# A change to a kernel

A Trainium2 kernel in raw Bass. Each change is traced through the code before it is run; then its result is given, and at the end why.

## The inputs

The reference program's inputs, by name, type and shape:

~~~text
x: float32 [64, 128, 512]
adj: float32 [64, 128, 128]
L0_gnn_n2e_q_w: float32 [512, 512]
L0_gnn_n2e_q_b: float32 [512]
L0_gnn_n2e_k_w: float32 [512, 512]
L0_gnn_n2e_k_b: float32 [512]
L0_gnn_n2e_v_w: float32 [512, 512]
L0_gnn_n2e_v_b: float32 [512]
L0_gnn_e2n_q_w: float32 [512, 512]
L0_gnn_e2n_q_b: float32 [512]
L0_gnn_e2n_k_w: float32 [512, 512]
L0_gnn_e2n_k_b: float32 [512]
L0_gnn_e2n_v_w: float32 [512, 512]
L0_gnn_e2n_v_b: float32 [512]
L0_gnn_norm1_g: float32 [512]
L0_gnn_norm1_b: float32 [512]
L0_gnn_norm2_g: float32 [512]
L0_gnn_norm2_b: float32 [512]
L0_gnn_norm3_g: float32 [512]
L0_gnn_norm3_b: float32 [512]
L0_gnn_ffn_w1: float32 [2048, 512]
L0_gnn_ffn_b1: float32 [2048]
L0_gnn_ffn_w2: float32 [512, 2048]
L0_gnn_ffn_b2: float32 [512]
~~~

## The kernel

This version passes the check below. Parts that the changes do not touch are left out, as marked.

~~~python
from contextlib import ExitStack
import concourse.bass as bass
from concourse import mybir
P = 128
D = 512
C = D // P
B = 64
T = B * P
GB = 4
GT = GB * P
NG = B // GB
H = 8
# ... lines 13 to 16 left out
EPS = 1e-5
# ... lines 18 to 36 left out
NORM_TILES = {"dve_scratch": [P, 2 + GB], "moments": [P, GB, 2], "spread": [P, GB], "rstd": [P, GB]}
def wait(engine, semaphore, value):
    if isinstance(value, int) and value <= 0:
        return
    engine.wait_ge(semaphore, value)
# ... lines 42 to 51 left out
def over_groups(engine, body, start=0):
# ... lines 53 to 61 left out
class Shared:
    def __init__(self, nc, ctx):
        def sb(n, shape, dtype=F32):
            return ctx.enter_context(nc.sbuf_tensor(n, shape, dtype))
        def sem(n):
            return ctx.enter_context(nc.semaphore(n))
        self.weight_hi = {w: sb(f"weight_{w}_hi", [P, C, D], F32R) for w in "vkq"}
        self.weight_lo = {w: sb(f"weight_{w}_lo", [P, C, D], F32R) for w in "vkq"}
        self.source_raw = sb("source_raw", [P, C, GT])
# ... lines 71 to 73 left out
        self.gain_row = sb("gain_row", [P, D])
        self.shift_row = sb("shift_row", [P, D])
        self.normed = sb("normed", [P, GB, D])
        self.turned = sb("turned", [P, 2, C, P])
        self.half = sb("minus_half", [P, GB])
# ... lines 79 to 85 left out
        self.proj_bank, self.score_bank = (
            [ctx.enter_context(nc.psum_tensor(f"{n}{i}", [P, 512], F32)) for i in range(count)]
            for n, count in (("proj", PROJ_BANKS), ("score", 2)))
        self.source_in, self.source_hi_ready, self.source_ready = sem("source_in"), sem("source_hi_ready"), sem("source_ready")
        self.bias_row_in, self.norm_in = sem("bias_row_in"), sem("norm_in")
        self.turned_out = [sem("turned_out0"), sem("turned_out1")]
class FeedForwardWeights:
    def __init__(self, nc, ctx, m, w1, w2, b1):
        with ExitStack() as reused:
            def sb(n, shape, dtype=F32R):
                return reused.enter_context(nc.sbuf_tensor(n, shape, dtype))
# ... lines 97 to 104 left out
        first, second, third = ((m.weight_hi[w], m.weight_lo[w]) for w in "vkq")
# ... lines 106 to 122 left out
    def load(self, sp, n):
        wait(sp, self.ready, n - 1)
        half = self.raw[:, 2 * (n % 2):2 * (n % 2) + 2, :]
        sp.dma_start(half, self.pieces[n][0]).then_inc(self.arrived[n % 2], 16)
    def high(self, act, n):
        act.wait_ge(self.arrived[n % 2], 16 * (n // 2 + 1))
        half = self.raw[:, 2 * (n % 2):2 * (n % 2) + 2, :]
        self.nc.scalar.copy(self.pieces[n][1], half).then_inc(self.hi_ready, 1)
    def low(self, dve, n):
        _, hi, lo = self.pieces[n]
        dve.wait_ge(self.hi_ready, n + 1)
        half = self.raw[:, 2 * (n % 2):2 * (n % 2) + 2, :]
        self.nc.vector.tensor_tensor(lo, half, hi.bitcast(F32), ALU.subtract).then_inc(self.ready, 1)
def attention_passes(nc, ctx, m, block, passes, feed_forward, nodes_features, residual, identity_in):
    last_group = 2 * NG
    def starts(group):
        return isinstance(group, int) and group == 0
    def ends(group):
        return isinstance(group, int) and group == last_group
    def opens(group):
        return isinstance(group, int) and group % NG == 0 and group < last_group
    def below(group, count):
        return isinstance(group, int) and group < count
    def at(group, value):
        return isinstance(group, int) and group == value
    def over_passes(engine, body):
        for n in range(2):
            def neighbours(group, parity):
                if isinstance(group, int):
                    body(group, parity, (group - 1) // NG, n, (group + 1) // NG)
                else:
                    body(group, parity, n, n, n)
            over_groups(engine, neighbours, n * NG)
# ... lines 156 to 158 left out
    def sem(n):
        return ctx.enter_context(nc.semaphore(f"att_{n}"))
    def bank(n):
        return ctx.enter_context(nc.psum_tensor(f"att_{n}", [P, 512], F32))
    wh, wl, source_raw, source_hi, source_lo = m.weight_hi, m.weight_lo, m.source_raw, m.source_hi, m.source_lo
    bias_v, turned, half = m.bias_row, m.turned, m.half
# ... lines 165 to 172 left out
    dve_scratch, moments, spread, rstd = (small[n] for n in NORM_TILES)
    with ExitStack() as early:
        weight_raw = {w: sb(f"weight_{w}_raw", [P, C, D], F32, early) for w in "vkq"}
    with ExitStack() as reused:
        query_raw = sb("query_raw", [P, C, GT], F32, reused)
        query_hi = sb("query_hi", [P, C, GT], F32R, reused)
        query_lo = sb("query_lo", [P, C, GT], F32R, reused)
        q_hi = sb("q_hi", [P, GT], F32R, reused)
        q_lo = sb("q_lo", [P, GT], F32R, reused)
        k_hi = sb("k_hi", [P, 2, GT], F32R, reused)
        k_lo = sb("k_lo", [P, 2, GT], F32R, reused)
# ... lines 184 to 191 left out
        pt_lo = sb("pt_lo", [P, UNIT, P], F16, reused)
        tokens = sb("tokens", [P, GB, D], F32, reused)
        even_sum = sb("even_sum", [P, GB, D], F32, reused)
    total = [even_sum, m.normed]
    weights_in = {w: sem(f"weight_{w}_in") for w in "vkq"}
    constants_in, query_in, adj_in = sem("constants_in"), sem("query_in"), sem("adj_in")
# ... lines 198 to 203 stand in the diff
    key_half_ready = sem("key_half_ready")
    projected, proj_hi_ready, proj_split = sem("projected"), sem("proj_hi_ready"), sem("proj_split")
    v_middle_ready, values_ready = sem("v_middle_ready"), sem("values_ready")
    mask_ready = sem("mask_ready")
    scored, masked, exped = sem("scored"), sem("masked"), sem("exped")
    p_hi_ready, p_lo_ready, hi_turned, lo_turned = sem("p_hi_ready"), sem("p_lo_ready"), sem("hi_turned"), sem("lo_turned")
    weighed, inverted = sem("weighed"), sem("inverted")
    biased, summed, stats_ready, moments_ready = sem("biased"), sem("summed"), sem("stats_ready"), sem("moments_ready")
    spread_ready, rstd_ready = sem("spread_ready"), sem("rstd_ready")
    centred = sem("centred")
    turned_ready, turned_copied = sem("turned_ready"), sem("turned_copied")
    turned_out = m.turned_out
    tokens_out = sem("tokens_out")
    source_view = [f.rearrange("(c p) t -> p c t", p=P) for f in (passes[0]["source"], passes[1]["source"], nodes_features)]
    query_view = passes[1]["query_source"].rearrange("(c p) t -> p c t", p=P)
    residual_view = residual.rearrange("(b p) d -> p b d", p=P)
    out_view = [p["out_features"].rearrange("(c p) t -> p c t", p=P) for p in passes]
    out_tokens_view = passes[1]["out_tokens"].rearrange("(b p) d -> p b d", p=P)
# ... lines 222 to 227 left out
    def pass_of(group, own):
        return group // NG if isinstance(group, int) else own
    def pair(data, u):
        return data[:, :, u * P:(u + 1) * P]
    def weight_in(sp, n, w):
        sp.dma_start(weight_raw[w][:], passes[n]["w" + w].rearrange("(c p) n -> p c n", p=P)).then_inc(weights_in[w], 16)
    def value_bias_in(sp, n):
        sp.dma_start(bias_v[:], row(passes[n]["bv"])).then_inc(bias_v_in, 16)
    def load_source(sp, g, own):
        sp.wait_ge(source_ready, C * g)
        n = pass_of(g, own)
        if n >= 1:
            for s in turned_out:
                sp.wait_ge(s, 32 * (g - NG + 1))
        sp.dma_start(source_raw[:], source_view[n][:, :, bass.ds((g - n * NG) * GT, GT)]).then_inc(source_in, 16)
    def load_tokens(sp, g, own, u):
        wait(sp, summed, C * (g - 1) + u + 1)
        n = pass_of(g, own)
        sp.dma_start(pair(tokens, u), residual_view[:, bass.ds((g - n * NG) * GB, GB), u * P:(u + 1) * P]).then_inc(tokens_in[u], 16)
    def turn_probabilities(sp, n):
        wait(sp, weighed, n)
# ... lines 249 to 255 left out
    def store_turned(sp, g, own, b):
        sp.wait_ge(turned_copied, GB * g + b + 1)
        n = pass_of(g, own)
        sp.dma_start(out_view[n][:, :, bass.ds((g - n * NG) * GT + b * P, P)], turned[:, b % 2]).then_inc(turned_out[b % 2], 16)
    def store_tokens(sp, g, parity):
        sp.wait_ge(centred, GB * g + GB)
        sp.sem_inc(sp_steps, 1)
# ... lines 263 to 270 stand in the diff
                           (bias_q[1][:], passes[1]["bq"]), (bias_k[1][:], passes[1]["bk"]),
                           (gain_column[0][:], passes[0]["gain"]), (shift_column[0][:], passes[0]["shift"]),
                           (gain_column[1][:], passes[1]["gain"]), (shift_column[1][:], passes[1]["shift"])):
            sp.dma_start(tile, data).then_inc(constants_in, 16)
        sp.dma_start(adj[:], passes[0]["adjacency"][:, 0:GB, :]).then_inc(adj_in, 16)
        load_source(sp, 1, 0)
        value_bias_in(sp, 0)
        load_tokens(sp, 0, 0, 0)
        def body(g, parity, before, own, after):
            if ends(g):
# ... lines 281 to 285 left out
            if not at(g, last_group - 1):
                following = g + 1 - after * NG
                sp.wait_ge(mask_ready, g + 1)
                sp.dma_start(adj[:], passes[after]["adjacency"][:, bass.ds(following * GB, GB), :]).then_inc(adj_in, 16)
            if starts(g):
                sp.wait_ge(weight_lo, 3 * C)
                for w in "vkq":
                    weight_in(sp, 1, w)
            if own == 1 and after == 1:
                sp.wait_ge(query_ready, C * (g + 1 - NG))
                sp.dma_start(query_raw[:], query_view[:, :, bass.ds((g + 1 - NG) * GT, GT)]).then_inc(query_in, 16)
            if after == 2:
                sp.wait_ge(query_ready, C * NG)
# ... lines 299 to 309 left out
            if not starts(g):
                store_turned(sp, g - 1, before, 0)
            if own != after and after == 1:
                sp.wait_ge(weight_lo, 4 * C)
                sp.dma_start(query_raw[:], query_view[:, :, 0:GT]).then_inc(query_in, 16)
                sp.wait_ge(biased, C * NG)
# ... lines 316 to 318 left out
            if not starts(g):
                store_turned(sp, g - 1, before, 1)
            turn_probabilities(sp, C * g + 2)
            if not starts(g):
                store_turned(sp, g - 1, before, 2)
                if before == 1:
# ... lines 325 to 329 left out
    def copy_turned(act, g, own, b):
        own = pass_of(g, own)
        act.wait_ge(turned_ready, GB * g + b + 1)
        wait(act, turned_out[b % 2], 16 * (2 * g + b // 2))
        for c in range(C):
            last = nc.scalar.activation(turned[:, b % 2, c, :], turn_bank[:, c * P:(c + 1) * P], ACT.Identity,
                                        bias=shift_column[own][:, c:c + 1], scale=gain_column[own][:, c:c + 1])
# ... lines 337 to 350 stand in the diff
        def value_high(g, parity, b):
            n = value_place(g, b)
            act.wait_ge(projected, n + 1)
            nc.scalar.copy(v_part[parity][0][:, b, :], value_bank(g, b)[:]).then_inc(proj_hi_ready, 1)
        def key_high(g, own, u):
            act.wait_ge(projected, key_place(g, u) + 1)
# ... lines 357 to 368 left out
        def probabilities_high(n, h):
            if h == 0:
                wait(act, hi_turned, 16 * n)
            act.wait_ge(exped, UNIT * n + 4 * h + 4)
            nc.scalar.copy(p_hi[:, 4 * h:4 * h + 4, :], probs[:, 4 * h:4 * h + 4, :]).then_inc(p_hi_ready, 1)
        def split_queries(g):
            act.wait_ge(query_in, 16 * (g - NG) + 16)
            if opens(g):
                act.wait_ge(weight_lo, 6 * C)
            for c in range(C):
# ... lines 379 to 385 stand in the diff
            n = C * g + u
            exponentials(n, u % 2, h)
        def body(g, parity, before, own, after):
            if ends(g):
                n = C * g - 1
                for h in range(2):
# ... lines 392 to 396 left out
            for u in range(C):
# ... lines 398 to 420 left out
                if u == 2 and not starts(g):
                    copy_turned(act, g - 1, before, 0)
                    copy_turned(act, g - 1, before, 1)
                if u == 3:
                    if own == 1 and after == 1:
                        split_queries(g + 1)
                    if not starts(g):
                        copy_turned(act, g - 1, before, 2)
                    if at(g, last_group - 1):
                        copy_turned(act, g - 1, before, 3)
# ... lines 431 to 439 left out
    def inverse_spread(pool, g):
        pool_gate(pool, moments_ready, GB * g + GB, pool_scratch)
        nc.gpsimd.tensor_scalar(spread[:], moments[:, :, 1], EPS, None, ALU.add).then_inc(spread_ready, 1)
        pool.wait_ge(spread_ready, g + 1)
        nc.gpsimd.tensor_tensor(rstd[:], spread[:], half[:], ALU.pow).then_inc(rstd_ready, 1)
    @block.gpsimd
    def _(pool):
        nc.gpsimd.memset(half[:], -0.5).then_inc(zeroed, 1)
        nc.gpsimd.memset(pool_scratch[:], 0.0).then_inc(zeroed, 1)
        pool.wait_ge(zeroed, 6)
        def value_low(g, parity, b):
# ... lines 451 to 453 left out
            nc.gpsimd.tensor_tensor(v_part[parity][2][:, b, :], v_rest[:, b % 2, :], v_part[parity][1][:, b, :],
                                    ALU.subtract).then_inc(values_ready, 1)
        def split_queries(g):
            for c in range(C):
                pool.wait_ge(query_hi_ready, C * (g - NG) + c + 1)
                nc.gpsimd.tensor_tensor(query_lo[:, c, :], query_raw[:, c, :], query_hi[:, c, :].bitcast(F32),
                                        ALU.subtract).then_inc(query_ready, 1)
        def split_source(g, parity, chunks):
            for c in chunks:
                pool.wait_ge(source_hi_ready, C * g + C + c + 1)
                nc.gpsimd.tensor_tensor(source_lo[1 - parity][:, c, :], source_raw[:, c, :],
                                        source_hi[1 - parity][:, c, :].bitcast(F32), ALU.subtract).then_inc(source_ready, 1)
        def add_bias(g, u):
            pool.wait_ge(tokens_in[u], 16 * g + 16)
            nc.gpsimd.tensor_tensor(pair(tokens, u), pair(tokens, u),
                                    bias_v[:, u * P:(u + 1) * P].rearrange("p (o d) -> p o d", o=1).to_broadcast([P, GB, P]),
                                    ALU.add).then_inc(biased, 1)
# ... lines 471 to 473 left out
        def body(g, parity, before, own, after):
            if ends(g):
# ... lines 476 to 482 left out
            if not starts(g):
                inverse_spread(pool, g - 1)
# ... lines 485 to 494 left out
    def centre(dve, g, parity):
        dve.wait_ge(rstd_ready, g + 1)
        for b in range(GB):
            data = total[parity][:, b, :]
            nc.vector.tensor_scalar(data, data, moments[:, b, 0:1], rstd[:, b:b + 1], ALU.subtract, ALU.mult).then_inc(centred, 1)
    def add_weighed(dve, g, parity, own, u):
# ... lines 501 to 506 left out
        if u == 0:
            wait(dve, centred, GB * (g - 1))
            wait(dve, turned_ready, GB * (g - 1))
            if own == 1:
                wait(dve, tokens_out, 16 * (g - 1 - NG))
        for j in range(UNIT):
            b, column = j // 2, u * P + (j % 2) * HD
            here = slice(column, column + HD)
            last = nc.vector.scalar_tensor_tensor(total[parity][:, b, here], out_bank[:, j * HD:(j + 1) * HD],
                                                  row_inverse[:, u % 2, j:j + 1], tokens[:, b, here], ALU.mult, ALU.add)
        last.then_inc(summed, 1)
        for b in range(GB):
            dve.wait_ge(summed, n + 1)
            nc.vector.bn_stats(stats[:, b, u, :], total[parity][:, b, u * P:(u + 1) * P]).then_inc(stats_ready, 1)
        if u == C - 1:
            for b in range(GB):
                gate(dve, stats_ready, GB * n + b + 1, dve_scratch[:, 2 + b:3 + b])
                nc.vector.bn_aggr(moments[:, b, :], stats[:, b, :, :].rearrange("p c s -> p (c s)")).then_inc(moments_ready, 1)
    @block.vector
    def _(dve):
        nc.vector.memset(k_hi[HD:P, 0, :].bitcast(F32), 0.0).then_inc(zeroed, 1)
# ... lines 528 to 535 stand in the diff
        for c in range(C):
# ... lines 537 to 543 stand in the diff
        def value_rest(g, parity, b):
            dve.wait_ge(proj_hi_ready, value_place(g, b) + 1)
            wait(dve, values_ready, GB * g + b - 1)
            nc.vector.tensor_tensor(v_rest[:, b % 2, :], value_bank(g, b)[:], v_part[parity][0][:, b, :],
                                    ALU.subtract).then_inc(proj_split, 1)
        def key_low(g, own, u):
            dve.wait_ge(key_half_ready, C * g + u + 1)
            nc.vector.scalar_tensor_tensor(k_lo[0:HD, 0, :], key_bank(u)[0:HD, :], bias_k[own][0:HD, u:u + 1],
                                           k_hi[0:HD, 0, :].bitcast(F32), ALU.add, ALU.subtract)
            dve.wait_ge(proj_hi_ready, key_place(g, u) + 1)
            nc.vector.scalar_tensor_tensor(k_lo[HD:P, 1, :], key_bank(u)[HD:P, :], bias_k[own][HD:P, u:u + 1],
                                           k_hi[HD:P, 1, :].bitcast(F32), ALU.add, ALU.subtract).then_inc(proj_split, 1)
        def query_low(g, own, u):
            dve.wait_ge(proj_hi_ready, query_place(g, u) + 1)
            nc.vector.scalar_tensor_tensor(q_lo[:], query_bank(u)[:], bias_q[own][:, u:u + 1], q_hi[:].bitcast(F32),
                                           ALU.add, ALU.subtract).then_inc(proj_split, 1)
        def mask_and_maximum(n, first):
            if first is not None:
                dve.wait_ge(mask_ready, first + 1)
            wait(dve, p_lo_ready, 2 * n)
            for h in range(2):
                gate(dve, scored, 2 * n + h + 1, dve_scratch[:, h:h + 1])
                for j in range(4):
                    nc.vector.tensor_tensor_reduce(
                        out=probs[:, 4 * h + j, :], in0=score_bank[h][:, j * P:(j + 1) * P],
                        in1=mask[:, 2 * h + j // 2, :], scale=-SCALE, scalar=LARGEST, op0=ALU.add, op1=ALU.min,
                        accum_out=minus_max[:, 4 * h + j:4 * h + j + 1]).then_inc(masked, 1)
        def probabilities_low(n, h):
            if h == 0:
                wait(dve, lo_turned, 16 * n)
            dve.wait_ge(p_hi_ready, 2 * n + h + 1)
            nc.vector.tensor_tensor(p_lo[:, 4 * h:4 * h + 4, :], probs[:, 4 * h:4 * h + 4, :], p_hi[:, 4 * h:4 * h + 4, :],
                                    ALU.subtract).then_inc(p_lo_ready, 1)
        def first_queries():
            for c in range(C):
                dve.wait_ge(query_hi_ready, c + 1)
                nc.vector.tensor_tensor(query_lo[:, c, :], query_raw[:, c, :], query_hi[:, c, :].bitcast(F32),
                                        ALU.subtract).then_inc(query_ready, 1)
        def body(g, parity, before, own, after):
            if ends(g):
# ... lines 584 to 590 left out
            for u in range(C):
# ... lines 592 to 598 left out
                if u == 0:
                    dve.wait_ge(adj_in, 16 * g + 16)
                    wait(dve, masked, UNIT * C * g)
                    nc.vector.tensor_scalar(mask[:], adj[:], 0.0, MASKED, ALU.is_le, ALU.mult).then_inc(mask_ready, 1)
# ... lines 603 to 608 left out
                if u == 2 and not starts(g):
                    centre(dve, g - 1, 1 - parity)
# ... lines 611 to 615 left out
                if u == 2 and own != after:
                    if after == 1:
                        weights_low(1, "v")
# ... lines 619 to 621 left out
                if u < 2:
                    if not starts(g):
                        add_weighed(dve, g - 1, 1 - parity, before, u + 2)
                else:
                    add_weighed(dve, g, parity, own, u - 2)
            if own != after and after == 1:
                weights_low(1, "k")
                weights_low(1, "q")
                first_queries()
        over_passes(dve, body)
    def turn(pe, g, parity, b):
        pe.wait_ge(centred, GB * g + b + 1)
        wait(pe, turned_copied, GB * g + b)
# ... lines 635 to 637 left out
    def weigh(pe, g, parity, u):
# ... lines 639 to 641 left out
        wait(pe, summed, n)
        pe.wait_ge(hi_turned, 16 * (n + 1))
        pe.wait_ge(lo_turned, 16 * (n + 1))
        for j in range(UNIT):
# ... lines 646 to 650 left out
            for i, (p, value) in enumerate(products):
# ... lines 652 to 654 left out
    def _(pe):
        def parts(a, b):
            return ((a[0], b[0]), (a[0], b[1]), (a[1], b[0]))
        def project(place, bank, products, chunks=range(C)):
            if chunks[0] == 0:
                wait(pe, proj_split, place - PROJ_BANKS + 1)
            for c in chunks:
                for i, (stationary, moving) in enumerate(products(c)):
                    last = nc.tensor.matmul(bank[:], stationary, moving, start=(c == 0 and i == 0), stop=(c == C - 1 and i == 2))
# ... lines 664 to 674 stand in the diff
                if midway is not None and c == 1:
                    turn(pe, *midway)
        def keys(g, parity, own, u):
            if opens(g) and u == 0:
                pe.wait_ge(weight_lo, 3 * C * own + 2 * C)
            x = [s[parity] for s in (source_hi, source_lo)]
            project(key_place(g, u) + skipped(g, u), key_bank(u), lambda c: parts([w[:, c, u * P:(u + 1) * P] for w in (wh["k"], wl["k"])],
                                                                  [s[:, c, :] for s in x]))
        def queries(g, parity, own, u):
            if u == 0:
                if own == 1:
                    pe.wait_ge(query_ready, C * (g - NG) + C)
# ... lines 687 to 689 left out
            project(query_place(g, u) + skipped(g, u), query_bank(u), lambda c: parts([w[:, c, u * P:(u + 1) * P] for w in (wh["q"], wl["q"])],
                                                                      [s[:, c, :] for s in x]))
        def scores(g, u, h):
# ... lines 693 to 697 left out
            for i in range(2):
# ... lines 699 to 701 left out
                for n, (q, k) in enumerate(products):
# ... lines 703 to 708 left out
        def body(g, parity, before, own, after):
            if ends(g):
# ... lines 711 to 737 left out
    def store_final_tokens(sp):
        store_tokens(sp, final, 1)
        sp.wait_ge(turned_ready, GB * last_group)
        sp.wait_ge(tokens_out, 16 * NG)
    return {
# ... lines 743 to 748 left out
        "centre": lambda dve: centre(dve, final, 1),
        "inverse_spread": lambda pool: inverse_spread(pool, final),
        "early_tokens_stored": (tokens_out, 16 * (NG - 1)),
# ... lines 752 to 754 left out
def feed_forward_pass(nc, ctx, m, block, weights, attention, source, nodes, x, b2, node_gain, node_shift, gain, shift, out):
    def starts(group):
        return isinstance(group, int) and group == 0
    def ends(group):
        return isinstance(group, int) and group == NG
    def whole(group):
        return not (isinstance(group, int) and group >= NG - 1)
    def sem(n):
# ... lines 763 to 772 stand in the diff
    stats = m.feed_forward["stats"]
    up_bank = m.proj_bank[0:2]
# ... lines 775 to 788 stand in the diff
    nodes_view = nodes.rearrange("(b p) d -> p b d", p=P)
# ... lines 790 to 795 stand in the diff
    SPLIT = 8
    @block.sync
    def _(sp):
        sp.wait_ge(*attention["residual_biased"])
        sp.dma_start(bias_2[:], row(b2)).then_inc(m.bias_row_in, 16)
        for tile, data in ((node_gain_row[:], row(node_gain)), (shift_row[:], row(node_shift))):
            sp.dma_start(tile, data).then_inc(node_rows_in, 16)
        def load_source(g):
            wait(sp, source_ready, C * (before + g))
            for s in m.turned_out:
                sp.wait_ge(s, 32 * (NG + g + 1))
            sp.dma_start(source_raw[:], source_view[:, :, bass.ds(g * GT, GT)]).then_inc(source_in, 16)
        for n in range(AHEAD, len(weights.pieces)):
            weights.load(sp, n)
        for b in range(GB):
            attention["store"](sp, b)
        attention["store_tokens"](sp)
        def body(g, parity):
# ... lines 814 to 841 stand in the diff
                sp.dma_start(tokens[:], nodes_view[:, bass.ds(g * GB, GB), :]).then_inc(tokens_in, 16)
        over_groups(sp, body)
        body(NG, 0)
        sp.wait_ge(stored, 16 * (NG - 1))
        sp.wait_ge(last_stored, 16 * GB)
    @block.scalar
    def _(act):
        act.wait_ge(weights.bias_1_in, 16)
        def hidden_high(g, c):
            act.wait_ge(activated, FC * g + c + 1)
            nc.scalar.copy(hidden_hi[:, c % 2, :], hidden[:, c % 2, :]).then_inc(hidden_hi_ready, 1)
        def body(g, parity):
            for c in range(FC):
                act.wait_ge(raised, FC * g + c + 1)
                wait(act, hidden_ready, FC * g + c - 1)
                nc.scalar.activation(hidden[:, c % 2, :], up_bank[c % 2][:], ACT.Gelu,
                                     bias=bias_1[:, c:c + 1]).then_inc(activated, 1)
                hidden_high(g, c)
                if starts(g) and AHEAD + c < len(weights.pieces):
                    if AHEAD + c == len(weights.pieces) - 2:
                        act.wait_ge(*attention["early_tokens_stored"])
# ... lines 863 to 869 stand in the diff
        over_groups(act, body)
    @block.gpsimd
    def _(pool):
        attention["inverse_spread"](pool)
        pool.wait_ge(m.bias_row_in, 3 * 16)
        pool.wait_ge(node_rows_in, 2 * 16)
# ... lines 876 to 902 stand in the diff
            nc.gpsimd.tensor_scalar(spread[:], moments[:, :, 1], EPS, None, ALU.add).then_inc(spread_ready, 1)
            pool.wait_ge(spread_ready, n + 1)
# ... lines 905 to 922 stand in the diff
                    pool.wait_ge(source_hi_ready, C * (before + g) + C + c + 1)
                    nc.gpsimd.tensor_tensor(source_lo[1 - parity][:, c, :], source_raw[:, c, :],
                                            source_hi[1 - parity][:, c, :].bitcast(F32), ALU.subtract).then_inc(source_ready, 1)
            if not ends(g):
                if starts(g):
                    pool.wait_ge(bias_joined, 1)
                pool.wait_ge(tokens_in, 16 * g + 16)
                for b in range(GB):
                    nc.gpsimd.tensor_tensor(tokens[:, b, :], tokens[:, b, :], node_gain_row[:], ALU.mult).then_inc(scaled, 1)
                    pool.wait_ge(scaled, GB * g + b + 1)
                    nc.gpsimd.tensor_tensor(tokens[:, b, :], tokens[:, b, :], bias_2[:], ALU.add).then_inc(biased, 1)
        over_groups(pool, body)
        finish()
    @block.vector
    def _(dve):
        def moments_of(g, norm, b):
            n = 2 * GB * g + GB * norm + b + 1
# ... lines 940 to 988 stand in the diff
                    dve.wait_ge(hidden_hi_ready, FC * g + c + 1)
                    nc.vector.tensor_tensor(hidden_lo[:, c % 2, :], hidden[:, c % 2, :], hidden_hi[:, c % 2, :].bitcast(F32),
                                            ALU.subtract).then_inc(hidden_ready, 1)
                if starts(g):
                    if AHEAD + c < len(weights.pieces):
                        weights.low(dve, AHEAD + c)
                    if c in WEIGH:
                        attention["add_last"](dve, 2 + WEIGH.index(c))
                    if c == CENTRE:
                        attention["centre"](dve)
                    continue
                if c == 0:
                    for b in range(GB):
                        dve.wait_ge(lowered, GB * (g - 1) + b + 1)
                        dve.wait_ge(biased, GB * (g - 1) + b + 1)
                        nc.vector.tensor_tensor(tokens[:, b, :], down_bank[b][:], tokens[:, b, :], ALU.add).then_inc(summed, 1)
                if 2 <= c < 2 + GB:
                    b = c - 2
# ... lines 1007 to 1019 stand in the diff
    def _(pe):
        for semaphore, value in attention["banks_free"]:
            pe.wait_ge(semaphore, value)
        def parts(a, b):
            return ((a[0], b[0]), (a[0], b[1]), (a[1], b[0]))
        def up(g, parity, c):
            if c == 0:
                pe.wait_ge(source_ready, C * (before + g) + C)
            if starts(g) and c % 4 == 0:
                pe.wait_ge(weights.ready, c + 2)
            wait(pe, activated, FC * g + c - 1)
            products = [p for k in range(C)
                        for p in parts([w[:, k, (c % 4) * P:(c % 4 + 1) * P] for w in weights.w1[c // 4]],
                                       [s[parity][:, k, :] for s in (source_hi, source_lo)])]
            for i, (w, s) in enumerate(products):
                last = nc.tensor.matmul(up_bank[c % 2][:], w, s, start=(i == 0), stop=(i == len(products) - 1))
            last.then_inc(raised, 1)
        def down(g, c):
            if starts(g) and c % 4 == 0:
                pe.wait_ge(weights.ready, c + 4)
            pe.wait_ge(hidden_ready, FC * g + c + 1)
            if c == 0:
                wait(pe, summed, GB * g)
            for b in range(GB):
                products = parts([h[:, c % 2, b * P:(b + 1) * P] for h in (hidden_hi, hidden_lo)],
                                 [w[:, c % 4, :] for w in weights.w2[c // 4]])
                for i, (h, w) in enumerate(products):
# ... lines 1047 to 1049 left out
        def body(g, parity):
            for c in range(FC):
                if not ends(g):
# ... lines 1053 to 1055 left out
                if c > 0 and not ends(g):
# ... lines 1057 to 1062 left out
        body(NG, 0)
def build(nc, xt, x, adj_t, adj, ident, n2e, e2n, ffn, scratch, out):
    with ExitStack() as ctx:
        m = Shared(nc, ctx)
        weights = FeedForwardWeights(nc, ctx, m, ffn["w1"], ffn["w2"], ffn["b1"])
        block = ctx.enter_context(nc.Block())
        last_norm = attention_passes(nc, ctx, m, block, (
            {"source": xt, "adjacency": adj_t, "out_features": scratch["edges_t"], **n2e},
            {"source": scratch["edges_t"], "query_source": xt, "adjacency": adj, "out_features": scratch["nodes_t"],
             "out_tokens": scratch["nodes"], **e2n}), weights, scratch["nodes_t"], x, ident)
        feed_forward_pass(nc, ctx, m, block, weights, last_norm, scratch["nodes_t"], scratch["nodes"], x,
# ... lines 1074 to 1093 left out
    for side, norm in (("n2e", "norm1"), ("e2n", "norm2")):
# ... lines 1095 to 1120 left out
~~~

## The check

Each version is built for the chip and then run in the instruction-level simulator with its race detector on. The run must end, and the outputs must be finite and agree with the reference within bounds. A version can fail by a data race, a semaphore race, a deadlock, NaN or inf, wrong values, a read of memory that it has not written, or a refusal by the build. The simulator fills memory that was never written with NaN and refuses most reads of bytes that still belong to an earlier tile. The race detector takes semaphore waits and drains, with what follows from them, as order. Queue order serves between TensorE's matmuls and transposes, except in the row-tile case below; on another engine it does not order a compute instruction's write after an earlier compute instruction's read, whatever the distance. It also counts as data races, when nothing orders them, two engines on one PSUM bank and 32-partition quadrant, reads included; two matmuls from different row tiles of one tiling mode into one bank and quadrant; and two Pool instructions in which different Q7 cores both read or both write the same 16 partitions, the cores being counted from each operand's start partition. A wait on an engine's compute instruction covers its earlier compute instructions. Most reads of SBUF or PSUM bytes last written under another tensor's name are refused, padding included.

## Change 1, to the kernel above

~~~diff
--- before.py
+++ after.py
@@ -198,6 +198,7 @@
     tokens_in = [sem(f"tokens_in{u}") for u in range(C)]
     source_in, bias_v_in = m.source_in, m.bias_row_in
     weight_hi, weight_lo = sem("weight_hi"), sem("weight_lo")
+    first_source_in, first_weight_in = ([sem(f"first_{w}_in{c}") for c in range(C)] for w in ("source", "weight"))
     zeroed, sp_steps = sem("zeroed"), sem("sp_steps")
     source_hi_ready, source_ready = m.source_hi_ready, m.source_ready
     query_hi_ready, query_ready = sem("query_hi_ready"), sem("query_ready")
@@ -263,8 +264,10 @@
         sp.dma_start(out_tokens_view[:, bass.ds((g - NG) * GB, GB), :], total[parity][:]).then_inc(tokens_out, 16)
     @block.sync
     def _(sp):
-        sp.dma_start(source_raw[:], source_view[0][:, :, 0:GT]).then_inc(source_in, 16)
-        weight_in(sp, 0, "v")
+        value_weights = passes[0]["wv"].rearrange("(c p) n -> p c n", p=P)
+        for c in range(C):
+            sp.dma_start(source_raw[:, c, :], source_view[0][:, c, 0:GT]).then_inc(first_source_in[c], 16)
+            sp.dma_start(weight_raw["v"][:, c, :], value_weights[:, c, :]).then_inc(first_weight_in[c], 16)
         weight_in(sp, 0, "k")
         weight_in(sp, 0, "q")
         for tile, data in ((identity[:], identity_in), (bias_q[0][:], passes[0]["bq"]), (bias_k[0][:], passes[0]["bk"]),
@@ -337,14 +340,16 @@
         last.then_inc(turned_copied, 1)
     @block.scalar
     def _(act):
-        act.wait_ge(source_in, 16)
         for c in range(C):
+            act.wait_ge(first_source_in[c], 16)
             nc.scalar.copy(source_hi[0][:, c, :], source_raw[:, c, :]).then_inc(source_hi_ready, 1)
+            act.wait_ge(first_weight_in[c], 16)
+            nc.scalar.copy(wh["v"][:, c, :], weight_raw["v"][:, c, :]).then_inc(weight_hi, 1)
         def weights_high(n, w):
-            act.wait_ge(weights_in[w], 16 * n + 16)
+            act.wait_ge(weights_in[w], 16 * n + (0 if w == "v" else 16))
             for c in range(C):
                 nc.scalar.copy(wh[w][:, c, :], weight_raw[w][:, c, :]).then_inc(weight_hi, 1)
-        for w in "vkq":
+        for w in "kq":
             weights_high(0, w)
         act.wait_ge(constants_in, 9 * 16)
         act.wait_ge(zeroed, 6)
@@ -379,7 +384,7 @@
                 nc.scalar.copy(query_hi[:, c, :], query_raw[:, c, :]).then_inc(query_hi_ready, 1)
         def split_source(g, parity, chunks):
             if chunks[0] == 0:
-                act.wait_ge(source_in, 16 * g + 32)
+                act.wait_ge(source_in, 16 * g + 16)
             for c in chunks:
                 nc.scalar.copy(source_hi[1 - parity][:, c, :], source_raw[:, c, :]).then_inc(source_hi_ready, 1)
         def softmax(g, u, h):
@@ -528,8 +533,8 @@
         nc.vector.memset(k_hi[0:HD, 1, :].bitcast(F32), 0.0).then_inc(zeroed, 1)
         nc.vector.memset(k_lo[HD:P, 0, :].bitcast(F32), 0.0).then_inc(zeroed, 1)
         nc.vector.memset(k_lo[0:HD, 1, :].bitcast(F32), 0.0).then_inc(zeroed, 1)
-        def weights_low(n, w):
-            for c in range(C):
+        def weights_low(n, w, chunks=range(C)):
+            for c in chunks:
                 dve.wait_ge(weight_hi, C * (3 * n + "vkq".index(w)) + c + 1)
                 nc.vector.tensor_tensor(wl[w][:, c, :], weight_raw[w][:, c, :], wh[w][:, c, :].bitcast(F32),
                                         ALU.subtract).then_inc(weight_lo, 1)
@@ -537,7 +542,8 @@
             dve.wait_ge(source_hi_ready, c + 1)
             nc.vector.tensor_tensor(source_lo[0][:, c, :], source_raw[:, c, :], source_hi[0][:, c, :].bitcast(F32),
                                     ALU.subtract).then_inc(source_ready, 1)
-        for w in "vkq":
+            weights_low(0, "v", range(c, c + 1))
+        for w in "kq":
             weights_low(0, w)
         dve.wait_ge(constants_in, 9 * 16)
         dve.wait_ge(zeroed, 6)
@@ -664,11 +670,13 @@
             if chunks[-1] == C - 1:
                 last.then_inc(projected, 1)
         def values(g, parity, own, b, midway=None):
-            if b == 0:
+            if b == 0 and not starts(g):
                 pe.wait_ge(source_ready, C * g + C)
             x = [s[parity] for s in (source_hi, source_lo)]
             for c in range(C):
                 if opens(g) and b == 0:
+                    if starts(g):
+                        pe.wait_ge(source_ready, c + 1)
                     pe.wait_ge(weight_lo, 3 * C * own + c + 1)
                 project(value_place(g, b), value_bank(g, b), lambda c: parts([s[:, c, b * P:(b + 1) * P] for s in x],
                                                                           [w[:, c, :] for w in (wh["v"], wl["v"])]), range(c, c + 1))
@@ -763,10 +771,10 @@
         return ctx.enter_context(nc.semaphore(f"ffn_{n}"))
     source_raw, source_hi, source_lo = m.source_raw, m.source_hi, m.source_lo
     bias_2, node_gain_row, shift_row, half = m.bias_row, m.gain_row, m.shift_row, m.half
-    gain_row = weights.raw[:, 0, :]
+    gain_row = m.turned[:, 0].rearrange("p c t -> p (c t)")
+    x_tile = weights.raw
     hidden, hidden_hi, hidden_lo = weights.hidden, weights.hidden_hi, weights.hidden_lo
     tokens = m.normed
-    x_tile = m.turned[:].rearrange("p i c t -> p i (c t)")
     bias_1 = m.feed_forward["bias_1"]
     pool_scratch = m.pool_scratch
     dve_scratch, moments, spread, rstd = (m.feed_forward[n] for n in NORM_TILES)
@@ -775,14 +783,13 @@
     down_bank = m.score_bank + m.proj_bank[2:4]
     tokens_in = sem("tokens_in")
     source_in, source_hi_ready, source_ready = m.source_in, m.source_hi_ready, m.source_ready
-    x_in = [sem("x_in0"), sem("x_in1")]
+    x_in, x_shifted = sem("x_in"), sem("x_shifted")
     before = 2 * NG
     raised, activated, hidden_hi_ready, hidden_ready = sem("raised"), sem("activated"), sem("hidden_hi_ready"), sem("hidden_ready")
     lowered, biased, summed = sem("lowered"), sem("biased"), sem("summed")
     stats_ready, moments_ready = sem("stats_ready"), sem("moments_ready")
     spread_ready, rstd_ready, centred = sem("spread_ready"), sem("rstd_ready"), sem("centred")
-    gained, shifted, topped = sem("gained"), sem("shifted"), sem("topped")
-    odd_step = sem("odd_step")
+    gained, topped = sem("gained"), sem("topped")
     node_rows_in, bias_joined, scaled = sem("node_rows_in"), sem("bias_joined"), sem("scaled")
     stored, last_stored = sem("stored"), sem("last_stored")
     source_view = source.rearrange("(c p) t -> p c t", p=P)
@@ -790,6 +797,7 @@
     x_view = x.rearrange("(b p) d -> p b d", p=P)
     out_view = out.rearrange("(b p) d -> p b d", p=P)
     AHEAD = 4
+    LAST_MOMENTS = ((0, 0), (0, 1), (1, 0), (0, 2), (1, 1), (0, 3), (1, 2), (1, 3))
     WEIGH = (0, 2)
     CENTRE = 4
     TURNS = 8
@@ -814,28 +822,21 @@
             if isinstance(g, int) and g == 1:
                 sp.wait_ge(bias_joined, 1)
                 sp.wait_ge(weights.ready, len(weights.pieces))
+                for stores in m.turned_out:
+                    sp.wait_ge(stores, 32 * before)
                 for tile, data in ((gain_row, row(gain)), (shift_row[:], row(shift))):
                     sp.dma_start(tile, data).then_inc(m.norm_in, 16)
             if whole(g) and not starts(g):
                 load_source(g + 1)
             if not starts(g):
-                for b in range(GB):
-                    n = GB * (g - 1) + b
-                    if b < 2 and isinstance(g, int) and g == 1:
-                        sp.wait_ge(m.turned_out[b], 32 * before)
-                    if b >= 2:
-                        if ends(g) and b % 2 == 1:
-                            sp.wait_ge(odd_step, 3)
-                        else:
-                            sp.wait_ge(topped, GB * (g - 1) + (1 if ends(g) else b - 1))
-                    sp.dma_start(x_tile[:, b % 2, :], x_view[:, (g - 1) * GB + b, :] if isinstance(g, int)
-                                 else x_view[:, bass.ds((g - 1) * GB + b, 1), :].rearrange("p b d -> p (b d)")).then_inc(x_in[b % 2], 16)
+                wait(sp, topped, GB * (g - 1))
+                sp.dma_start(x_tile[:], x_view[:, bass.ds((g - 1) * GB, GB), :]).then_inc(x_in, 16)
                 if ends(g):
                     for b in range(GB):
-                        sp.wait_ge(centred, 2 * GB * (g - 1) + GB + b + 1)
+                        sp.wait_ge(centred, GB * (g - 1) + b + 1)
                         sp.dma_start(out_view[:, (g - 1) * GB + b, :], tokens[:, b, :]).then_inc(last_stored, 16)
                     return
-                wait(sp, centred, 2 * GB * g)
+                wait(sp, centred, GB * g)
                 sp.dma_start(out_view[:, bass.ds((g - 1) * GB, GB), :], tokens[:]).then_inc(stored, 16)
             if not ends(g):
                 wait(sp, stored, 16 * g)
@@ -863,7 +864,7 @@
                     weights.high(act, AHEAD + c)
                 if SPLIT <= c < SPLIT + C and whole(g):
                     if c == SPLIT:
-                        act.wait_ge(source_in, 16 * (before + g) + 32)
+                        act.wait_ge(source_in, 16 * (before + g) + 16)
                     nc.scalar.copy(source_hi[1 - parity][:, c - SPLIT, :], source_raw[:, c - SPLIT, :]).then_inc(source_hi_ready, 1)
                 if starts(g) and TURNS <= c < TURNS + GB:
                     attention["copy_turned"](act, c - TURNS)
@@ -876,27 +877,14 @@
         nc.gpsimd.tensor_tensor(bias_2[:], bias_2[:], shift_row[:], ALU.add).then_inc(bias_joined, 1)
         def finish():
             g = NG - 1
-            done = 2 * g
-            for pair in range(2):
-                graphs = slice(2 * pair, 2 * pair + 2)
-                pool.wait_ge(moments_ready, 2 * GB * g + 2 * pair + 2)
-                nc.gpsimd.tensor_scalar(spread[:, graphs], moments[:, graphs, 1], EPS, None, ALU.add).then_inc(spread_ready, 1)
-                pool.wait_ge(spread_ready, done + pair + 1)
-                nc.gpsimd.tensor_tensor(rstd[:, graphs], spread[:, graphs], half[:, graphs], ALU.pow).then_inc(rstd_ready, 1)
-            for n, b in enumerate((0, 2)):
-                step = GB * g + n + 1
-                pool.wait_ge(centred, 2 * GB * g + b + 1)
-                nc.gpsimd.tensor_tensor(tokens[:, b, :], tokens[:, b, :], gain_row, ALU.mult).then_inc(gained, 1)
-                pool.wait_ge(gained, step)
-                nc.gpsimd.tensor_tensor(tokens[:, b, :], tokens[:, b, :], shift_row[:], ALU.add).then_inc(shifted, 1)
-                pool.wait_ge(shifted, step)
-                pool.wait_ge(x_in[0], 16 * (2 * g + n + 1))
-                nc.gpsimd.tensor_tensor(tokens[:, b, :], tokens[:, b, :], x_tile[:, 0, :], ALU.add).then_inc(topped, 1)
-            pool.wait_ge(moments_ready, 2 * GB * NG)
-            pool.wait_ge(centred, 2 * GB * g + GB)
-            nc.gpsimd.tensor_scalar(spread[:], moments[:, :, 1], EPS, None, ALU.add).then_inc(spread_ready, 1)
-            pool.wait_ge(spread_ready, done + 3)
-            nc.gpsimd.tensor_tensor(rstd[:], spread[:], half[:], ALU.pow).then_inc(rstd_ready, 1)
+            pool.wait_ge(x_in, 16 * NG)
+            for b in range(GB):
+                nc.gpsimd.tensor_tensor(x_tile[:, b, :], x_tile[:, b, :], shift_row[:], ALU.add).then_inc(x_shifted, 1)
+            for n, (norm, b) in enumerate(LAST_MOMENTS):
+                pool.wait_ge(moments_ready, 2 * GB * g + n + 1)
+                nc.gpsimd.tensor_scalar(spread[:, b:b + 1], moments[:, b, 1:2], EPS, None, ALU.add).then_inc(spread_ready, 1)
+                pool.wait_ge(spread_ready, 2 * g + n + 1)
+                nc.gpsimd.tensor_tensor(rstd[:, b:b + 1], spread[:, b:b + 1], half[:, b:b + 1], ALU.pow).then_inc(rstd_ready, 1)
         def inverse_spread(g, norm):
             n = 2 * g + norm
             pool_gate(pool, moments_ready, GB * (n + 1), pool_scratch)
@@ -905,18 +893,12 @@
             nc.gpsimd.tensor_tensor(rstd[:], spread[:], half[:], ALU.pow).then_inc(rstd_ready, 1)
         def body(g, parity):
             if not starts(g):
-                inverse_spread(g - 1, 0)
                 if isinstance(g, int) and g == 1:
                     pool.wait_ge(m.norm_in, 2 * 16)
+                pool.wait_ge(x_in, 16 * g)
                 for b in range(GB):
-                    n = GB * (g - 1) + b + 1
-                    pool.wait_ge(centred, 2 * GB * (g - 1) + b + 1)
-                    nc.gpsimd.tensor_tensor(tokens[:, b, :], tokens[:, b, :], gain_row, ALU.mult).then_inc(gained, 1)
-                    pool.wait_ge(gained, n)
-                    nc.gpsimd.tensor_tensor(tokens[:, b, :], tokens[:, b, :], shift_row[:], ALU.add).then_inc(shifted, 1)
-                    pool.wait_ge(shifted, n)
-                    pool.wait_ge(x_in[b % 2], 16 * (2 * (g - 1) + b // 2 + 1))
-                    nc.gpsimd.tensor_tensor(tokens[:, b, :], tokens[:, b, :], x_tile[:, b % 2, :], ALU.add).then_inc(topped, 1)
+                    nc.gpsimd.tensor_tensor(x_tile[:, b, :], x_tile[:, b, :], shift_row[:], ALU.add).then_inc(x_shifted, 1)
+                inverse_spread(g - 1, 0)
                 inverse_spread(g - 1, 1)
             if whole(g):
                 for c in range(C):
@@ -940,49 +922,48 @@
             nc.vector.bn_stats(stats[:, b, :], tokens[:, b, :]).then_inc(stats_ready, 1)
             gate(dve, stats_ready, n, dve_scratch[:, b:b + 1])
             nc.vector.bn_aggr(moments[:, b, :], stats[:, b, :]).then_inc(moments_ready, 1)
-        def centre(g, norm):
-            dve.wait_ge(rstd_ready, 2 * g + norm + 1)
-            for b in range(GB):
-                nc.vector.tensor_scalar(tokens[:, b, :], tokens[:, b, :], moments[:, b, 0:1], rstd[:, b:b + 1],
-                                        ALU.subtract, ALU.mult).then_inc(centred, 1)
+        def spread_by_gain(g, b):
+            nc.vector.scalar_tensor_tensor(tokens[:, b, :], tokens[:, b, :], moments[:, b, 0:1], gain_row,
+                                           ALU.subtract, ALU.mult).then_inc(gained, 1)
+        def top(g, b):
+            dve.wait_ge(x_shifted, GB * g + b + 1)
+            nc.vector.scalar_tensor_tensor(tokens[:, b, :], tokens[:, b, :], rstd[:, b:b + 1], x_tile[:, b, :],
+                                           ALU.mult, ALU.add).then_inc(topped, 1)
+        def normalise(b):
+            nc.vector.tensor_scalar(tokens[:, b, :], tokens[:, b, :], moments[:, b, 0:1], rstd[:, b:b + 1],
+                                    ALU.subtract, ALU.mult).then_inc(centred, 1)
         def finish():
             g = NG - 1
-            def second_moments(n, b):
-                dve.wait_ge(centred, 2 * GB * g + GB)
-                if b % 2 == 0:
-                    dve.wait_ge(topped, GB * g + b // 2 + 1)
-                else:
-                    dve.wait_ge(odd_step, 3 * (b // 2) + 3)
+            count = {event: n for n, event in enumerate(LAST_MOMENTS)}
+            def last_moments(norm, b):
+                n = 2 * GB * g + count[norm, b] + 1
                 nc.vector.bn_stats(stats[:, b, :], tokens[:, b, :]).then_inc(stats_ready, 1)
-                dve.wait_ge(stats_ready, 2 * GB * g + GB + n + 1)
+                dve.wait_ge(stats_ready, n)
                 nc.vector.bn_aggr(moments[:, b, :], stats[:, b, :]).then_inc(moments_ready, 1)
+            def second(b):
+                dve.wait_ge(rstd_ready, 2 * g + count[0, b] + 1)
+                dve.wait_ge(gained, GB * g + b + 1)
+                top(g, b)
+                dve.wait_ge(topped, GB * g + b + 1)
+                last_moments(1, b)
+            def third(b):
+                dve.wait_ge(rstd_ready, 2 * g + count[1, b] + 1)
+                normalise(b)
             for b in range(GB):
                 dve.wait_ge(lowered, GB * g + b + 1)
                 dve.wait_ge(biased, GB * g + b + 1)
                 nc.vector.tensor_tensor(tokens[:, b, :], down_bank[b][:], tokens[:, b, :], ALU.add).then_inc(summed, 1)
                 dve.wait_ge(summed, GB * g + b + 1)
-                moments_of(g, 0, b)
-            for b in range(GB):
-                dve.wait_ge(rstd_ready, 2 * g + b // 2 + 1)
-                nc.vector.tensor_scalar(tokens[:, b, :], tokens[:, b, :], moments[:, b, 0:1], rstd[:, b:b + 1],
-                                        ALU.subtract, ALU.mult).then_inc(centred, 1)
-            for n, b in enumerate((1, 3)):
-                dve.wait_ge(centred, 2 * GB * g + b + 1)
-                nc.vector.tensor_tensor(tokens[:, b, :], tokens[:, b, :], gain_row, ALU.mult).then_inc(odd_step, 1)
-                dve.wait_ge(odd_step, 3 * n + 1)
-                nc.vector.tensor_tensor(tokens[:, b, :], tokens[:, b, :], shift_row[:], ALU.add).then_inc(odd_step, 1)
-                dve.wait_ge(odd_step, 3 * n + 2)
-                dve.wait_ge(x_in[1], 16 * (2 * g + n + 1))
-                if b == 3:
-                    second_moments(0, 1)
-                    second_moments(1, 0)
-                nc.vector.tensor_tensor(tokens[:, b, :], tokens[:, b, :], x_tile[:, 1, :], ALU.add).then_inc(odd_step, 1)
-            second_moments(2, 3)
-            second_moments(3, 2)
-            dve.wait_ge(rstd_ready, 2 * g + 3)
-            for b in range(GB):
-                nc.vector.tensor_scalar(tokens[:, b, :], tokens[:, b, :], moments[:, b, 0:1], rstd[:, b:b + 1],
-                                        ALU.subtract, ALU.mult).then_inc(centred, 1)
+                last_moments(0, b)
+                dve.wait_ge(moments_ready, 2 * GB * g + count[0, b] + 1)
+                spread_by_gain(g, b)
+                if b >= 1:
+                    second(b - 1)
+                if b >= 2:
+                    third(b - 2)
+            second(GB - 1)
+            third(GB - 2)
+            third(GB - 1)
         def body(g, parity):
             for c in range(FC):
                 if not ends(g):
@@ -1007,13 +988,24 @@
                     dve.wait_ge(summed, GB * (g - 1) + b + 1)
                     moments_of(g - 1, 0, b)
                 if c == 6:
-                    centre(g - 1, 0)
+                    if isinstance(g, int) and g == 1:
+                        dve.wait_ge(m.norm_in, 2 * 16)
+                    for b in range(GB):
+                        dve.wait_ge(moments_ready, 2 * GB * (g - 1) + b + 1)
+                        spread_by_gain(g - 1, b)
+                if c == 8:
+                    dve.wait_ge(rstd_ready, 2 * (g - 1) + 1)
+                    for b in range(GB):
+                        dve.wait_ge(gained, GB * (g - 1) + b + 1)
+                        top(g - 1, b)
                 if c == 10:
                     for b in range(GB):
                         dve.wait_ge(topped, GB * (g - 1) + b + 1)
                         moments_of(g - 1, 1, b)
                 if c == 12:
-                    centre(g - 1, 1)
+                    dve.wait_ge(rstd_ready, 2 * (g - 1) + 2)
+                    for b in range(GB):
+                        normalise(b)
         over_groups(dve, body)
         finish()
     @block.tensor
~~~

### Trace

1. Hunks in order.
 - `first_source_in`, `first_weight_in`: eight new semaphores.
 - Sync preamble: source group 0 and the pass-0 `wv` load go as four chunk pairs, each on its own semaphore.
 - ScalarE preamble: chunk copies of source and v weights interleave; `weights_high` waits 0 instead of 16 for v at n=0, so 16 at n=1.
 - `split_source` waits 16 less.
 - `weights_low` takes `chunks`; v chunk c follows source chunk c.
 - `values`: group 0 waits per chunk.
 - FFN: `gain_row` moves to `m.turned[:, 0]`, `x_tile` becomes all of `weights.raw`; `x_in` is one semaphore, `x_shifted` is new, `shifted` and `odd_step` go.
 - Sync, Pool and VectorE bodies and both `finish` functions are rewritten around `spread_by_gain`, `top`, `normalise`.

2. `source_in`. Does removing one increment leave a wait short? Group 0 no longer counts, so group k's load brings it to 16k. `split_source` in body g consumes group g+1: 16g+16. At g=0 that is 16, from `load_source(sp, 1, 0)`. In the FFN, body g needs load `before+g+1`, and the wait is `16 * (before + g) + 16`. Both printed consumers shifted alike.

3. `weights_in["v"]`. Pass 0 no longer touches it; `weight_in(sp, 1, "v")` brings it to 16, and `weights_high(1, "v")` waits 16. k and q still get 16 and 32. The reload waits `weight_lo, 3 * C`, which follows all pass-0 reads of `weight_raw`.

4. Preamble order. ScalarE waits each chunk's own semaphore, so no partial count of two DMAs is mistaken; the Trainium skill warns that two in-flight DMAs sharing one semaphore can satisfy a wait early, and here each has its own. `weight_hi` rises v0..v3, then k, q; VectorE waits c+1 for v and `C * (3n + index) + c + 1` for the others, unchanged. `load_source(1)` overwrites `source_raw` after `source_ready` 4, which follows VectorE's reads, each after ScalarE's copy.

5. TensorE at g=0, b=0: chunk c waits `source_ready` c+1 and `weight_lo` c+1. Each increment is VectorE's low part, itself after the high part, so both halves of both operands are ready. At b=1..3 all four chunks have been waited. At g=NG, `not starts(g)` restores the full wait. Nothing early is read.

6. `gain_row` in `turned`. Could the DMA hit a store still reading `turned`? At g=1 sync waits both `turned_out` at 32*before = 1024. Each parity gets two stores of 16 per group over 32 groups: 1024. Every store has landed, and each followed `turned_copied`. The view is [128, 512], contiguous, same tensor name. VectorE waits `norm_in` 32 at g=1, c==6 before its first read.

7. `x_tile` in `weights.raw`. Shape [P, 4, 512] from the two-slot halves. Who last used it? `low` reads it after `high`, and `ready` follows; sync waits `weights.ready, len(weights.pieces)` at g=1 before the load. So every old reader is finished. The load writes all four slots before Pool reads them after `x_in` 16g.

8. Reuse of `x_tile`. Body g loads x for group g-1 after `topped` GB*(g-1): g=1 waits nothing, g=2 waits 4, g=NG=16 waits 60. Group g-2's four `top` calls make that count, and each waited `x_shifted`, so both Pool's writes and VectorE's reads precede the new DMA. One `x_in` increment is in flight at a time.

9. Steady VectorE body, group k=g-1. c 2..5 make moments 8k+1..8k+4; c==6 waits each, which also closes bn_stats's read before `tokens` is overwritten. c==8 waits `rstd_ready` 2k+1, `gained` 4k+b+1, `x_shifted` 4k+b+1. c==10 waits `topped`, then rewrites `stats` and `moments`; their readers were closed by the moments wait, `gained`, and Pool's rstd. c==12 waits `rstd_ready` 2k+2. The arithmetic is (t - mean)*gain*rstd + (x + shift), as before.

10. Does Pool overwrite `rstd` under `top`? `inverse_spread(k, 1)` waits moments 8k+8, after all four `topped` waits. Does group k+1 overwrite `moments` or `rstd` under `normalise`? Its `tokens` sum waits `biased`, after `tokens_in`, after `stored`, after `centred` 4(k+1), which counts every `normalise`. Closed transitively.

11. Circular wait? Pool body g waits `x_in` first, before its source split. Sync's `load_source(g+1)` in body g needs `source_ready` C*(before+g+1), made by Pool body g-1. Behind that, the x load waits for the previous group's `topped`. No cycle.

12. `finish`, g=15. VectorE's loop issues moments (0,0); (0,1),(1,0); (0,2),(1,1); (0,3),(1,2); then (1,3): exactly `LAST_MOMENTS`. Pool counts: `spread_ready` starts at 30, waits 30+n+1; `rstd_ready` likewise, and `second(0)` waits 31, `third(0)` waits 33, `third(3)` 38. `moments_ready` waits 121..128.

13. Column hazards in `finish`. Pool's (1,b) rewrite of `rstd[:, b]` follows moments (1,b), which follows `topped` b. `spread[:, b]` was last read by the pow that `second(b)` waited for. `stats[:, b]` at (1,b) follows the moments wait for (0,b). `moments[:, b]` at (1,b) follows `gained` b and Pool's rstd. `third` runs b = 0,1,2,3, matching sync's `centred` 60+b+1 and the per-b output DMA.

14. Operand legality. All operands start at partition 0, so VectorE's inputs share a quadrant, and the Trainium skill ties the two-input hang to different start quadrants. Pool touches only SBUF. SBUF gains no tensor, and the semaphore total stays under the 256 on the core, of which some are reserved. Some FFN allocation lines are left out, but the whole of `raw` was already the staging buffer.

15. Weighing: every moved wait balances. The riskiest new access is the whole-tile x DMA into `weights.raw` at g=1, closed by `sp.wait_ge(weights.ready, len(weights.pieces))`; next is the gain row in `turned`, closed by 32*before. The forecast is a pass, with residual doubt in the unprinted lines.

Verdict before the run: it passes the check (chance of passing: 84 in 100).

### Result

The version passed the check.

## Why change 1 passed

A near version failed with a data race:

~~~text
RaceCondition: Single-core race (core 0)
READ(turned) without proper synchronization with prior op WRITE(turned) that updates norm_in to 16, but this READ only waited on norm_in >= 0. The prior op is SDMA packets on HWDGE queue of SP (qSPDynamicHW) engines 0,1,2,3,4,5,6,7,8,9,10,11,12,13,14,15 (#654 on engine 0).
Prior Instruction I-12196 :  SP DMACopy wait:S[turned_out1]>=1024 out=[dt.float32@turned_set:[[1024, 128], [1, 512]]] in=[dt.float32@in_norm_g_set:[[0, 128], [1, 512]]] queue=qSPDynamicHW mode=Copy oob_is_err=True cce_op=AluOpType.bypass single_packet=False ant_dge_precooked=True  update:S[norm_in]+=16
[cut]
~~~

From that version to this one:

~~~diff
--- before.py
+++ after.py
@@ -989,4 +989,6 @@
                     moments_of(g - 1, 0, b)
                 if c == 6:
+                    if isinstance(g, int) and g == 1:
+                        dve.wait_ge(m.norm_in, 2 * 16)
                     for b in range(GB):
                         dve.wait_ge(moments_ready, 2 * GB * (g - 1) + b + 1)
~~~

The easiest place to break was the new reader of `gain_row`. The change moves that row to `m.turned[:, 0].rearrange("p c t -> p (c t)")`, filled by a DMA at g == 1, and moves the steady groups' gain multiply from Pool to VectorE's `spread_by_gain`. Pool's own `pool.wait_ge(m.norm_in, 2 * 16)` does not cover VectorE there: without a wait of its own, VectorE's c == 6 branch waits only `moments_ready`, which its own `bn_aggr` raises, and Pool's `rstd_ready` is not waited until c == 8, after the read. What orders the read is `dve.wait_ge(m.norm_in, 2 * 16)` at c == 6 for g == 1.

The near version lacks exactly those two lines. Its message names a READ(turned) that "only waited on norm_in >= 0" against the SP DMA that writes `turned` and takes `norm_in` to 16. That DMA waits `turned_out1` >= 1024, matching `32 * before`. The message as shown here does not name the reader, but in the printed code `gain_row` is read only in `spread_by_gain`, first at c == 6, and the two added lines stand directly before that read. One wait at g == 1 serves later groups, since VectorE runs its instructions after it and the row is not reloaded.

The rule is the checker's, shown in the message: a read of DMA-written bytes must be ordered after that DMA's completion; here a wait on its completion semaphore, made directly or through a chain of waits, does that. The DMA skill page says the same: only the full increment means the data has landed.

On a chip. No chip run of this version is shown, and a pass in the simulator leaves that open.

The trace in hindsight. Step 6 decided it: "VectorE waits `norm_in` 32 at g=1, c==6 before its first read" names the exact line the near version lacks. Recounted: `before` is 2 * 16 = 32, so 32 * before is 1024, as the message prints; `LAST_MOMENTS` gives `rstd_ready` waits 31 and 38 and `moments_ready` 121 to 128. Step 14 rested partly on left-out allocation lines, and step 15 kept doubt over unprinted lines; the pass settles both for the simulator only.

To carry over. When a change moves the use of a DMA-loaded row to another engine, check that this engine itself waits on the load's semaphore, directly or through a chain, before its first read; the old reader's wait may come too late to cover it.
